# A change to a kernel

A Trainium2 kernel in raw Bass. Each change is traced through the code before it is run; then its result is given, and at the end why.

## The inputs

From the reference program:

~~~python
kernel_name = 'mk_adaln_ffn_d1_seqx_r8_412954'
_drawn_inputs = setup_inputs
def setup_inputs(seed: int=0):
    np.random.seed(seed)
    _w = jnp.asarray
    def _rec_inputs():
        import jax
        import jax.numpy as jnp
        _rk = jax.random.key(seed)
        x = -7.109e-05 + 0.9999 * jax.random.normal(jax.random.fold_in(_rk, 1), (64, 32, 256), jnp.float32)
        _lenS = 32 - jax.random.randint(jax.random.fold_in(_rk, 7), (64,), 0, max(1, 32 // 4) + 1, jnp.int32)
        _lenS2 = 32 - jax.random.randint(jax.random.fold_in(_rk, 8), (64,), 0, max(1, 32 // 4) + 1, jnp.int32)
        itok_B_1_198 = jax.random.randint(jax.random.fold_in(_rk, 11), (64,), 1, 199, jnp.int32)
        return (x, itok_B_1_198)
    x, itok_B_1_198 = _rec_inputs()
    def _L0_cond_setup():
        import jax, jax.numpy as jnp
        import numpy as np
        B, C, T = (128, 32, 256)
        S, D = (200, 32)
        key = jax.random.key(seed)
        k1, k2, k3 = jax.random.split(key, 3)
        x = jax.random.normal(k1, (B, C, T), dtype=jnp.float32)
        conditions = jax.random.randint(k2, (B,), 0, S, dtype=jnp.int64)
        weights = jax.random.normal(k3, (S, C, D), dtype=jnp.float32) / jnp.sqrt(jnp.float32(C))
        return {'x': x, 'conditions': conditions, 'weights': weights}
    _L0_cond_all = _L0_cond_setup()
    _L0_cond_in = {k: v for k, v in _L0_cond_all.items() if k in ('weights',)}
    del _L0_cond_all
    def _L0_ffn_setup():
        import jax, jax.numpy as jnp
        import numpy as np
        H = 256
        I = 176
        E = 8
        K = 2
        B, S = (2, 256)
        key = jax.random.key(seed)
        k0, k1, k2, k3, k4 = jax.random.split(key, 5)
        scale = 1.0 / np.sqrt(H)
        x = jax.random.normal(k0, (B, S, H), dtype=jnp.float32)
        Wr = jax.random.normal(k1, (H, E), dtype=jnp.float32) * scale
        Wg = jax.random.normal(k2, (E, H, I), dtype=jnp.float32) * scale
        Wu = jax.random.normal(k3, (E, H, I), dtype=jnp.float32) * scale
        Wd = jax.random.normal(k4, (E, I, H), dtype=jnp.float32) * (1.0 / np.sqrt(I))
        return {'x': x, 'Wr': Wr, 'Wg': Wg, 'Wu': Wu, 'Wd': Wd}
    _L0_ffn_all = _L0_ffn_setup()
    _L0_ffn_in = {k: v for k, v in _L0_ffn_all.items() if k in ('Wr', 'Wg', 'Wu', 'Wd')}
    del _L0_ffn_all
    return {'x': x, 'itok_B_1_198': itok_B_1_198, 'L0_cond_weights': _L0_cond_in['weights'], 'L0_ffn_Wr': _L0_ffn_in['Wr'], 'L0_ffn_Wg': _L0_ffn_in['Wg'], 'L0_ffn_Wu': _L0_ffn_in['Wu'], 'L0_ffn_Wd': _L0_ffn_in['Wd']}
def setup_inputs(seed=0):
    import zlib
    import numpy as np
    out = dict(_drawn_inputs(seed))
    spreads = {}
    factors = {}
    for name, (base, spread) in spreads.items():
        noise = np.random.default_rng([zlib.crc32(name.encode()), seed]).standard_normal(out[name].shape)
        drawn = base * np.exp(spread * noise) if base else spread * noise
        out[name] = jnp.asarray(drawn.astype(out[name].dtype))
    for name, factor in factors.items():
        out[name] = (out[name] * factor).astype(out[name].dtype)
    return out
~~~

## The kernel

This version passes the check below. Lines that stand in the diff are not repeated here, as marked.

~~~python
from contextlib import ExitStack
import concourse.bass as bass
from concourse import mybir
ALU = mybir.AluOpType
ACT = mybir.ActivationFunctionType
AX_X = mybir.AxisListType.X
F32 = mybir.dt.float32
F32R = mybir.dt.float32r
I32 = mybir.dt.int32
P = 128
DMA = 16
def adaln_ffn_kernel(nc, x, token_id, cond_w, w_router, w_gate, w_up, w_down, out):
    B, C, H = x.shape
    S, _, D = cond_w.shape
    E, _, I = w_gate.shape
    TOK = B * D
    F = E * I
    FT = F // P
    KT = H // P
    NT = 512
    CH = TOK // NT
    G = TOK // P
    GC = NT // P
    Q = P // C
    assert C == D == 32 and F % P == 0 and H % P == 0 and TOK % NT == 0 and E == 8
    WP = 4
    EP = E // WP
    PF = EP * I
    STAGE = 3
    DT = 3
    DP = -(-FT // DT)
# ... lines 32 to 40 stand in the diff
    comb_rows = comb_dram.rearrange("(e g) p -> e (g p)", e=E)
    expert_rows = []
    for j in range(FT):
        rows = []
        for e in range(j * P // I, (j * P + P - 1) // I + 1):
            rows.append((e, max(e * I - j * P, 0), min((e + 1) * I - j * P, P)))
        expert_rows.append(rows)
    def piece_of(j):
        return (j * P + P - 1) // PF
# ... lines 50 to 66 stand in the diff
        wr_stage = sb("wr_stage", [P, KT, E])
        wr_parts = sb("wr_parts", [P, KT, 2 * E], F32R)
        gu_stage = sb("gu_stage", [P, STAGE, 2, KT, PF])
        d_stage = sb("d_stage", [P, DSTAGE, DT, H])
        wg_hi = sb("wg_hi", [P, KT, F], F32R)
        wg_lo = sb("wg_lo", [P, KT, F], F32R)
        wu_hi = sb("wu_hi", [P, KT, F], F32R)
        wu_lo = sb("wu_lo", [P, KT, F], F32R)
        wd_hi = sb("wd_hi", [P, FT, H], F32R)
        wd_lo = sb("wd_lo", [P, FT, H], F32R)
        ident = sb("ident", [P, P])
        rank = sb("rank", [P, E])
        logit = sb("logit", [P, G, 2 * E])
        prob = sb("prob", [P, G, E])
        pick = sb("pick", [P, G, E])
        first = sb("first", [P, G, E])
        left = sb("left", [P, G, E])
        best = sb("best", [P, 6, G])
# ... lines 85 to 114 stand in the diff
        wr_hi_done = sem("wr_hi_done")
        wr_done = sem("wr_done")
        gu_hi_done = sem("gu_hi_done")
        gu_lo_done = sem("gu_lo_done")
# ... lines 119 to 124 stand in the diff
        comb_t_ready = sem("comb_t_ready")
        comb_t_done = sem("comb_t_done")
        gate_ready = sem("gate_ready")
        up_ready = sem("up_ready")
        silu_done = sem("silu_done")
        su_done = sem("su_done")
        hid_done = sem("hid_done")
# ... lines 132 to 137 stand in the diff
        def dist(slot_of, j):
            d = 1
            while slot_of((j - d) % FT) != slot_of(j):
                d += 1
            return d
        def bank_of(j):
            return 2 if j == FT - 1 else j % 2
        def wait_tile(eng, semaphore, c, j):
            if isinstance(c, int):
# ... lines 147 to 157 stand in the diff
                             ).then_inc(x_in[c], DMA)
            def load_gate_up(w):
                if w >= STAGE:
                    sp.wait_ge(gu_hi_done, w - STAGE + 1)
                    sp.wait_ge(gu_lo_done, w - STAGE + 1)
                for n, src in enumerate((w_gate, w_up)):
                    for k in range(KT):
                        dst = gu_stage[:, w % STAGE, n, k, :].rearrange("p (e i) -> p e i", e=EP)
                        sp.dma_start(dst, src[w * EP:(w + 1) * EP, k * P:(k + 1) * P, :]
                                     .rearrange("e p i -> p e i")).then_inc(gu_in[w], DMA)
            def load_down(w):
                if w >= DSTAGE:
                    sp.wait_ge(d_hi_done, w - DSTAGE + 1)
                    sp.wait_ge(d_lo_done, w - DSTAGE + 1)
                n = min(DT, FT - w * DT)
                sp.dma_start(d_stage[:, w % DSTAGE, 0:n, :], wd_v[:, w * DT:w * DT + n, :]
                             ).then_inc(d_in[w], DMA)
            load_gate_up(0)
            load_down(0)
            load_gate_up(1)
            load_gate_up(2)
            load_down(1)
            def broadcast_comb(c, j):
                for e, lo, hi in expert_rows[j]:
                    sp.dma_start(comb_bc[lo:hi, j, :],
                                 comb_rows[e:e + 1, bass.ts(c, NT)].broadcast_to((hi - lo, NT))
                                 ).then_inc(comb_in[j], DMA)
            sp.wait_ge(comb_t_done, 1)
            sp.dma_start(comb_dram, comb_t[:, :]).then_inc(comb_out, DMA)
            sp.wait_ge(comb_out, DMA)
            for j in range(FT):
                broadcast_comb(0, j)
            load_gate_up(3)
            load_down(2)
            load_down(3)
            with sp.Fori(1, CH) as c:
                for j in range(FT):
                    wait_tile(sp, hid_done, c - 1, j)
# ... lines 196 to 215 stand in the diff
                    s = slice(w * PF, (w + 1) * PF)
                    last = pool.tensor_tensor(lo[:, :, s], gu_stage[:, w % STAGE, n, :, :],
                                              hi[:, :, s].bitcast(F32), ALU.subtract)
                last.then_inc(gu_lo_done, 1)
            def low_parts_down(w):
                n = min(DT, FT - w * DT)
                pool.wait_ge(d_hi_done, w + 1)
                s = slice(w * DT, w * DT + n)
                pool.tensor_tensor(wd_lo[:, s, :], d_stage[:, w % DSTAGE, 0:n, :],
                                   wd_hi[:, s, :].bitcast(F32), ALU.subtract).then_inc(d_lo_done, 1)
            for w in range(WP):
                low_parts_gate_up(w)
# ... lines 228 to 240 stand in the diff
                    last = act.activation(hi[:, :, w * PF:(w + 1) * PF], gu_stage[:, w % STAGE, n, :, :],
                                          ACT.Copy)
                last.then_inc(gu_hi_done, 1)
            def high_parts_down(w):
                n = min(DT, FT - w * DT)
# ... lines 246 to 289 stand in the diff
                    activate(c, j)
                    if j == LAG:
# ... lines 292 to 319 stand in the diff
            def low_parts_z(n):
# ... lines 321 to 341 stand in the diff
                instruction.then_inc(route, 1)
                dve.wait_ge(route, step[0])
# ... lines 344 to 355 stand in the diff
            def take_best(of, value, mask):
                routed(dve.reduce_max(best[:, value, :], of, AX_X))
                routed(dve.tensor_tensor(pick[:, :, :], of, per_token(value), ALU.is_equal))
                routed(dve.tensor_tensor(pick[:, :, :], pick[:, :, :], rank_v, ALU.mult))
# ... lines 360 to 407 stand in the diff
                    g = c * GC + i
                    last = pe.matmul(z_bank[n % 4][:, i * P:(i + 1) * P], x_sb[:, g, k * P:(k + 1) * P],
                                     cond_diag[:, g, :, :].rearrange("p q d -> p (q d)"),
                                     start=True, stop=True)
                last.then_inc(z_ready, 1)
            pe.wait_ge(wr_done, 1)
            for g in range(G):
                if g % GC == 0:
# ... lines 416 to 422 stand in the diff
                parts = [(w, z, k) for k in range(KT) for w, z in ((w_hi, z_hi), (w_lo, z_hi), (w_hi, z_lo))]
                for m, (w, z, k) in enumerate(parts):
                    last = pe.matmul(bank_ap, w(k), z_at(z, k), start=(m == 0), stop=(m == len(parts) - 1))
                last.then_inc(done, 1)
            def gate_up(c, j):
# ... lines 428 to 439 stand in the diff
                if j == 0 and not (isinstance(c, int) and c == 0):
                    pe.wait_ge(out_t_done, KT * c)
                for k in range(KT):
                    hs = slice(k * P, (k + 1) * P)
# ... lines 444 to 478 stand in the diff
                    gate_up(c, j)
                    if j < LAG:
                        down(c - 1, FT - LAG + j)
                    else:
                        down(c, j - LAG)
                    if j == 3:
                        transpose_out(c - 1)
            for j in range(FT - LAG, FT):
                down(CH - 1, j)
            transpose_out(CH - 1)
def kernel(x, itok_B_1_198, L0_cond_weights, L0_ffn_Wr, L0_ffn_Wg, L0_ffn_Wu, L0_ffn_Wd):
    import numpy as np
    import concourse.bacc as bacc
    from concourse.bass_utils import run_bass_kernel_spmd
    nc = bacc.Bacc("TRN2", target_bir_lowering=False, num_devices=1)
    inputs = dict(x=x, token_id=itok_B_1_198, cond_w=L0_cond_weights, w_router=L0_ffn_Wr,
                  w_gate=L0_ffn_Wg, w_up=L0_ffn_Wu, w_down=L0_ffn_Wd)
    arrays, args = {}, []
    for name, value in inputs.items():
        a = np.ascontiguousarray(value)
        arrays[name] = a
        args.append(nc.dram_tensor(name, a.shape, mybir.dt.from_np(a.dtype), kind="ExternalInput").ap())
    args.append(nc.dram_tensor("out", arrays["x"].shape, F32, kind="ExternalOutput").ap())
    adaln_ffn_kernel(nc, *args)
    result = run_bass_kernel_spmd(nc, [arrays], core_ids=[0])
    return result.results[0]["out"]
~~~

## The check

Each version is built for the chip and then run in the instruction-level simulator with its race detector on. The run must end, and the outputs must be finite and agree with the reference within bounds. A version can fail by a data race, a semaphore race, a deadlock, NaN or inf, wrong values, a read of memory that it has not written, or a refusal by the build. The simulator fills memory that was never written with NaN and refuses most reads of bytes that still belong to an earlier tile.

## Change 1, to the kernel above

~~~diff
--- before.py
+++ after.py
@@ -32,9 +32,10 @@
     DSTAGE = 2
     HS = 4
     LAG = 2
+    LAG0 = 4
     x_v = x.rearrange("(g q) c t -> (q c) g t", q=Q)
     out_v = out.rearrange("(g q) c t -> (q c) g t", q=Q)
-    cond_rows = cond_w.rearrange("s c d -> (s c) d")
+    cond_rows = cond_w.rearrange("s c d -> s (c d)")
     wr_v = w_router.rearrange("(k p) e -> p k e", p=P)
     wd_v = w_down.rearrange("e i h -> (e i) h").rearrange("(j p) h -> p j h", p=P)
     comb_dram = nc.dram_tensor("comb_dram", [E * G, P], F32, kind="Internal").ap()
@@ -50,17 +51,13 @@
     with ExitStack() as ctx:
         def sb(name, shape, dt=F32):
             return ctx.enter_context(nc.sbuf_tensor(name, shape, dt))
-        def bank(name):
-            return ctx.enter_context(nc.psum_tensor(name, [P, NT], F32))
+        def two_banks(name):
+            return ctx.enter_context(nc.psum_tensor(name, [P, 2, NT], F32))
         def sem(name):
             return ctx.enter_context(nc.semaphore(name))
         x_sb = sb("x_sb", [P, G, H])
-        ids = sb("ids", [P, B], I32)
-        ids_f = sb("ids_f", [P, B])
-        chan = sb("chan", [P, 1], I32)
-        chan_f = sb("chan_f", [P, 1])
-        row_idx = sb("row_idx", [P, G], I32)
-        cond_sb = sb("cond_sb", [P, G, D])
+        ids = sb("ids", [B, 1], I32)
+        row_idx = sb("row_idx", [B, 1], I32)
         cond_diag = sb("cond_diag", [P, G, Q, D])
         z_hi = sb("z_hi", [P, KT, TOK], F32R)
         z_lo = sb("z_lo", [P, KT, TOK], F32R)
@@ -85,30 +82,41 @@
         comb = sb("comb", [P, E, G])
         comb_t = sb("comb_t", [P, P])
         comb_bc = sb("comb_bc", [P, FT, NT])
+        cond_sb = comb_bc[0:B, 0:2, :].rearrange("b s n -> b (s n)")
+        cond_dc = comb_bc[0:B, 2:4, :].rearrange("b s (d c) -> b (s d) c", c=C)
         silu_g = sb("silu_g", [P, 2, NT])
-        hid = sb("hid", [P, 2, NT])
+        hid = sb("hid", [P, HS, NT])
         hid_hi = sb("hid_hi", [P, HS, NT], F32R)
         hid_lo = sb("hid_lo", [P, HS, NT], F32R)
         out_t = sb("out_t", [P, KT, NT])
-        ps_g = [bank("ps_g0"), bank("ps_g1")]
-        ps_u = [bank("ps_u0"), bank("ps_u1")]
-        ps_o = [bank("ps_o0"), bank("ps_o1")]
-        ps_s = [bank("ps_s0"), bank("ps_s1")]
-        gate_bank = [ps_s[0] if j == FT - 1 else ps_g[j % 2] for j in range(FT)]
-        up_bank = [ps_s[1] if j == FT - 1 else ps_u[j % 2] for j in range(FT)]
-        z_bank = [ps_g[0], ps_g[1], ps_u[0], ps_u[1]]
+        ps_g = two_banks("ps_g")
+        ps_u = two_banks("ps_u")
+        ps_o = two_banks("ps_o")
+        ps_s = two_banks("ps_s")
+        gate_bank = [ps_s[:, 0, :] if j == FT - 1 else ps_g[:, j % 2, :] for j in range(FT)]
+        up_bank = [ps_s[:, 1, :] if j == FT - 1 else ps_u[:, j % 2, :] for j in range(FT)]
+        z_bank = [ps_g[:, 0, :], ps_g[:, 1, :], ps_u[:, 0, :], ps_u[:, 1, :]]
+        logit_bank = ps_s[:, 0, 0:G * 2 * E]
+        comb_bank = ps_s[:, 1, 0:P]
+        tr_view = ps_s[:, :, :].rearrange("p b (g k t) -> p b g k t", g=2, k=KT)
+        M = D // Q
+        cond_t = ps_o[:, 0, :].rearrange("p (m b) -> p m b", m=M)
         ids_in = sem("ids_in")
         x_in = [sem(f"x_in{c}") for c in range(CH)]
         wr_in = sem("wr_in")
         gu_in = [sem(f"gu_in{w}") for w in range(WP)]
         d_in = [sem(f"d_in{w}") for w in range(DP)]
-        cond_in = [sem(f"cond_in{c}") for c in range(CH)]
+        cond_in = sem("cond_in")
         comb_out = sem("comb_out")
         comb_in = [sem(f"comb_in{j}") for j in range(FT)]
         stored = sem("stored")
         consts = sem("consts")
-        idx_step = sem("idx_step")
-        diag_done = sem("diag_done")
+        idx_done = sem("idx_done")
+        dc_act = sem("dc_act")
+        dc_dve = sem("dc_dve")
+        cond_t_ready = sem("cond_t_ready")
+        diag_act = sem("diag_act")
+        diag_dve = sem("diag_dve")
         z_ready = sem("z_ready")
         z_hi_done = sem("z_hi_done")
         z_lo_done = sem("z_lo_done")
@@ -119,6 +127,7 @@
         d_hi_done = sem("d_hi_done")
         d_lo_done = sem("d_lo_done")
         logit_ready = sem("logit_ready")
+        logit_done = sem("logit_done")
         route = sem("route")
         exp_done = sem("exp_done")
         comb_ready = sem("comb_ready")
@@ -132,6 +141,7 @@
         hi_done = sem("hi_done")
         lo_done = sem("lo_done")
         down_done = sem("down_done")
+        sum_ready = sem("sum_ready")
         out_t_done = sem("out_t_done")
         tr_ready = sem("tr_ready")
         add_done = sem("add_done")
@@ -147,11 +157,22 @@
                 if c * FT + j + 1 <= 0:
                     return
             eng.wait_ge(semaphore, c * FT + (j + 1))
+        ACT_R = 1
+        def columns_first(copy, half, *how):
+            ds = slice(half * D // 2, (half + 1) * D // 2)
+            src = cond_sb[:, :].rearrange("b (c d) -> b d c", c=C)[:, ds, :]
+            return copy(cond_dc[:, ds, :], src, *how)
+        def diagonal_blocks(copy, rs, *how):
+            for q in range(Q):
+                for r in rs:
+                    src = cond_t[r * C:(r + 1) * C, :, :].rearrange("c m (g q) -> c q g m", q=Q)
+                    dst = cond_diag[q * C:(q + 1) * C, :, q, :].rearrange("c g (m r) -> c r g m", r=Q)
+                    last = copy(dst[:, r, :, :], src[:, q, :, :], *how)
+            return last
         block = ctx.enter_context(nc.Block())
         @block.sync
         def _(sp):
-            sp.dma_start(ids[:, :], token_id.rearrange("(a b) -> a b", a=1).broadcast_to((P, B))
-                         ).then_inc(ids_in, DMA)
+            sp.dma_start(ids[:, :], token_id.rearrange("(b a) -> b a", a=1)).then_inc(ids_in, DMA)
             sp.dma_start(wr_stage[:, :, :], wr_v).then_inc(wr_in, DMA)
             for c in range(CH):
                 sp.dma_start(x_sb[:, c * GC:(c + 1) * GC, :], x_v[:, c * GC:(c + 1) * GC, :]
@@ -196,20 +217,18 @@
                     broadcast_comb(c, j)
         @block.gpsimd
         def _(pool):
-            pool.iota(chan[:, :], pattern=[[0, 1]], base=0, channel_multiplier=1).then_inc(consts, 1)
+            pool.memset(ident[:, :], 0.0).then_inc(consts, 1)
+            pool.wait_ge(consts, 1)
+            pool.affine_select(out=ident[:, :], in_=ident[:, :], compare_op=ALU.not_equal, fill=1.0,
+                               base=0, pattern=[[-1, P]], channel_multiplier=1).then_inc(consts, 1)
+            pool.wait_ge(idx_done, 1)
+            pool.indirect_dma_start(
+                out=cond_sb[:, :], out_offset=None, in_=cond_rows,
+                in_offset=bass.IndirectOffsetOnAxis(ap=row_idx[:, 0:1], axis=0),
+            ).then_inc(cond_in, DMA)
             pool.memset(cond_diag[:, :, :, :], 0.0).then_inc(consts, 1)
-            pool.memset(ident[:, :], 0.0).then_inc(consts, 1)
             for e in range(E):
                 pool.memset(rank[:, e:e + 1], float(E - e)).then_inc(consts, 1)
-            pool.wait_ge(idx_step, 5)
-            for g in range(G):
-                pool.indirect_dma_start(
-                    out=cond_sb[:, g, :], out_offset=None, in_=cond_rows,
-                    in_offset=bass.IndirectOffsetOnAxis(ap=row_idx[:, g:g + 1], axis=0),
-                ).then_inc(cond_in[g // GC], DMA)
-            pool.wait_ge(consts, 3)
-            pool.affine_select(out=ident[:, :], in_=ident[:, :], compare_op=ALU.not_equal, fill=1.0,
-                               base=0, pattern=[[-1, P]], channel_multiplier=1).then_inc(consts, 1)
             def low_parts_gate_up(w):
                 pool.wait_ge(gu_hi_done, w + 1)
                 for n, (hi, lo) in enumerate(((wg_hi, wg_lo), (wu_hi, wu_lo))):
@@ -228,13 +247,6 @@
                 low_parts_down(w)
         @block.scalar
         def _(act):
-            act.wait_ge(wr_in, DMA)
-            act.activation(wr_parts[:, :, 0:E], wr_stage[:, :, :], ACT.Copy).then_inc(wr_hi_done, 1)
-            for n in range(CH * KT):
-                c, k = divmod(n, KT)
-                act.wait_ge(z_ready, n + 1)
-                act.activation(z_hi[:, k, c * NT:(c + 1) * NT], z_bank[n % 4][:, :], ACT.Copy
-                               ).then_inc(z_hi_done, 1)
             def high_parts_gate_up(w):
                 act.wait_ge(gu_in[w], 2 * KT * DMA)
                 for n, hi in enumerate((wg_hi, wu_hi)):
@@ -246,44 +258,61 @@
                 act.wait_ge(d_in[w], DMA)
                 act.activation(wd_hi[:, w * DT:w * DT + n, :], d_stage[:, w % DSTAGE, 0:n, :],
                                ACT.Copy).then_inc(d_hi_done, 1)
-            high_parts_gate_up(0)
+            act.wait_ge(wr_in, DMA)
+            act.activation(wr_parts[:, :, 0:E], wr_stage[:, :, :], ACT.Copy).then_inc(wr_hi_done, 1)
+            act.wait_ge(cond_in, DMA)
+            columns_first(act.activation, 0, ACT.Copy).then_inc(dc_act, 1)
+            act.wait_ge(consts, 3)
+            act.wait_ge(cond_t_ready, 1)
+            diagonal_blocks(act.activation, range(ACT_R), ACT.Copy).then_inc(diag_act, 1)
+            for n in range(CH * KT):
+                c, k = divmod(n, KT)
+                act.wait_ge(z_ready, n + 1)
+                act.activation(z_hi[:, k, c * NT:(c + 1) * NT], z_bank[n % 4], ACT.Copy
+                               ).then_inc(z_hi_done, 1)
+                if n == 3:
+                    high_parts_gate_up(0)
             act.wait_ge(logit_ready, 1)
-            act.activation(logit[:, :, :], ps_s[0][:, 0:G * 2 * E].rearrange("p (g e) -> p g e", g=G),
-                           ACT.Copy).then_inc(exp_done, 1)
-            high_parts_down(0)
+            act.activation(logit[:, :, :], logit_bank.rearrange("p (g e) -> p g e", g=G), ACT.Copy
+                           ).then_inc(logit_done, 1)
+            high_parts_gate_up(1)
             act.wait_ge(route, 3)
             act.activation(prob[:, :, :], left[:, :, :], ACT.Exp).then_inc(exp_done, 1)
-            high_parts_gate_up(1)
-            act.wait_ge(comb_t_ready, 1)
-            act.activation(comb_t[:, :], ps_s[1][:, 0:P], ACT.Copy).then_inc(comb_t_done, 1)
+            high_parts_down(0)
             def activate(c, j):
                 wait_tile(act, gate_ready, c, j)
                 wait_tile(act, su_done, c, j - dist(lambda i: i % 2, j))
-                act.activation(silu_g[:, j % 2, :], gate_bank[j][:, :], ACT.Silu).then_inc(silu_done, 1)
+                act.activation(silu_g[:, j % 2, :], gate_bank[j], ACT.Silu).then_inc(silu_done, 1)
             def split_high(c, j):
                 wait_tile(act, hid_done, c, j)
                 wait_tile(act, down_done, c, j - dist(lambda i: i % HS, j))
-                act.activation(hid_hi[:, j % HS, :], hid[:, j % 2, :], ACT.Copy).then_inc(hi_done, 1)
+                act.activation(hid_hi[:, j % HS, :], hid[:, j % HS, :], ACT.Copy).then_inc(hi_done, 1)
             def evacuate(c):
-                wait_tile(act, down_done, c, FT - 1)
-                act.wait_ge(tr_ready, 2 * c) if not isinstance(c, int) or c > 0 else None
+                if not isinstance(c, int) or c > 0:
+                    act.wait_ge(tr_ready, KT * c)
                 for k in range(KT):
-                    act.activation(out_t[:, k, :], ps_o[k][:, :], ACT.Copy).then_inc(out_t_done, 1)
-            def store(c):
-                act.wait_ge(add_done, 2 * c + 2)
-                act.dma_start(out_v[:, bass.ts(c, GC), :], x_sb[:, bass.ts(c, GC), :]).then_inc(stored, DMA)
+                    if k < KT - 1:
+                        act.wait_ge(sum_ready, (KT - 1) * c + (k + 1))
+                    else:
+                        wait_tile(act, down_done, c, FT - 1)
+                    act.activation(out_t[:, k, :], ps_o[:, k, :], ACT.Copy).then_inc(out_t_done, 1)
+            for j in range(LAG0):
+                activate(0, j)
+                if j == 1:
+                    high_parts_gate_up(2)
+                if j == 2:
+                    high_parts_down(1)
+            act.wait_ge(comb_t_ready, 1)
+            act.activation(comb_t[:, :], comb_bank, ACT.Copy).then_inc(comb_t_done, 1)
             for j in range(FT):
-                activate(0, j)
                 split_high(0, j)
-                if j == 0:
-                    high_parts_gate_up(2)
+                if j + LAG0 < FT:
+                    activate(0, j + LAG0)
                 if j == 1:
-                    high_parts_down(1)
-                if j == 3:
                     high_parts_gate_up(3)
+                if j == 2:
+                    high_parts_down(2)
                 if j == 4:
-                    high_parts_down(2)
-                if j == 6:
                     high_parts_down(3)
             with act.Fori(1, CH) as c:
                 for j in range(FT):
@@ -292,28 +321,20 @@
                         evacuate(c - 1)
                     split_high(c, j)
                     if j == 6:
-                        store(c - 1)
+                        act.wait_ge(add_done, KT * c)
+                        act.dma_start(out_v[:, bass.ds((c - 1) * GC, GC), :],
+                                      x_sb[:, bass.ds((c - 1) * GC, GC), :]).then_inc(stored, DMA)
             evacuate(CH - 1)
-            store(CH - 1)
-            act.wait_ge(stored, CH * DMA)
+            for k in range(KT):
+                act.wait_ge(add_done, KT * (CH - 1) + k + 1)
+                at = slice((CH - 1) * GC, CH * GC), slice(k * P, (k + 1) * P)
+                act.dma_start(out_v[:, at[0], at[1]], x_sb[:, at[0], at[1]]).then_inc(stored, DMA)
+            act.wait_ge(stored, (CH - 1 + KT) * DMA)
         @block.vector
         def _(dve):
             dve.wait_ge(ids_in, DMA)
-            dve.tensor_scalar(ids_f[:, :], ids[:, :], 0.0, float(S - 1), ALU.max, ALU.min).then_inc(idx_step, 1)
-            dve.wait_ge(consts, 1)
-            dve.tensor_copy(chan_f[:, :], chan[:, :]).then_inc(idx_step, 1)
-            dve.wait_ge(idx_step, 2)
-            for q in range(1, Q):
-                s = slice(q * C, (q + 1) * C)
-                last = dve.tensor_scalar(chan_f[s, :], chan_f[s, :], float(-q * C), None, ALU.add)
-            last.then_inc(idx_step, 1)
-            dve.wait_ge(idx_step, 3)
-            ids_v = ids_f[:, :].rearrange("p (g q) -> p q g", q=Q)
-            for q in range(Q):
-                s = slice(q * C, (q + 1) * C)
-                last = dve.tensor_scalar(row_idx[s, :], ids_v[s, q, :], float(C), chan_f[s, 0:1],
-                                         ALU.mult, ALU.add)
-            last.then_inc(idx_step, 2)
+            dve.tensor_scalar(row_idx[:, :], ids[:, :], 0.0, float(S - 1), ALU.max, ALU.min
+                              ).then_inc(idx_done, 1)
             dve.wait_ge(wr_hi_done, 1)
             dve.tensor_tensor(wr_parts[:, :, E:2 * E], wr_stage[:, :, :],
                               wr_parts[:, :, 0:E].bitcast(F32), ALU.subtract).then_inc(wr_done, 1)
@@ -321,21 +342,29 @@
                 c, k = divmod(n, KT)
                 s = slice(c * NT, (c + 1) * NT)
                 dve.wait_ge(z_hi_done, n + 1)
-                dve.tensor_tensor(z_lo[:, k, s], z_bank[n % 4][:, :], z_hi[:, k, s].bitcast(F32),
+                dve.tensor_tensor(z_lo[:, k, s], z_bank[n % 4], z_hi[:, k, s].bitcast(F32),
                                   ALU.subtract).then_inc(z_lo_done, 1)
-            dve.wait_ge(consts, 2)
-            for c in range(CH):
-                dve.wait_ge(cond_in[c], GC * DMA)
-                gs = slice(c * GC, (c + 1) * GC)
-                for q in range(Q):
-                    s = slice(q * C, (q + 1) * C)
-                    last = dve.tensor_copy(cond_diag[s, gs, q, :], cond_sb[s, gs, :])
-                last.then_inc(diag_done, 1)
-                if c > 0:
-                    for k in range(KT):
-                        low_parts_z((c - 1) * KT + k)
-            for k in range(KT):
-                low_parts_z((CH - 1) * KT + k)
+            dve.wait_ge(cond_in, DMA)
+            columns_first(dve.tensor_copy, 1).then_inc(dc_dve, 1)
+            dve.wait_ge(consts, 3)
+            dve.wait_ge(cond_t_ready, 1)
+            diagonal_blocks(dve.tensor_copy, range(ACT_R, Q)).then_inc(diag_dve, 1)
+            for n in range(CH * KT):
+                low_parts_z(n)
+            def gated(c, j):
+                t = hid[:, j % HS, :]
+                wait_tile(dve, silu_done, c, j)
+                wait_tile(dve, up_ready, c, j)
+                wait_tile(dve, lo_done, c, j - dist(lambda i: i % HS, j))
+                dve.tensor_tensor(t, up_bank[j], silu_g[:, j % 2, :], ALU.mult).then_inc(su_done, 1)
+            def combined(c, j):
+                t = hid[:, j % HS, :]
+                wait_tile(dve, su_done, c, j)
+                dve.wait_ge(comb_in[j], (c + 1) * (DMA * len(expert_rows[j])))
+                dve.tensor_tensor(t, t, comb_bc[:, j, :], ALU.mult).then_inc(hid_done, 1)
+                wait_tile(dve, hi_done, c, j)
+                dve.tensor_tensor(hid_lo[:, j % HS, :], t, hid_hi[:, j % HS, :].bitcast(F32),
+                                  ALU.subtract).then_inc(lo_done, 1)
             step = [0]
             def routed(instruction):
                 step[0] += 1
@@ -344,12 +373,12 @@
             def per_token(n):
                 return best[:, n, :].unsqueeze(2).broadcast_to((P, G, E))
             rank_v = rank[:, :].unsqueeze(1).broadcast_to((P, G, E))
-            dve.wait_ge(exp_done, 1)
+            dve.wait_ge(logit_done, 1)
             dve.wait_ge(consts, 3 + E)
             routed(dve.tensor_tensor(prob[:, :, :], logit[:, :, 0:E], logit[:, :, E:2 * E], ALU.add))
             routed(dve.reduce_max(best[:, 0, :], prob[:, :, :], AX_X))
             routed(dve.tensor_tensor(left[:, :, :], prob[:, :, :], per_token(0), ALU.subtract))
-            dve.wait_ge(exp_done, 2)
+            dve.wait_ge(exp_done, 1)
             routed(dve.reduce_sum(best[:, 1, :], prob[:, :, :], AX_X))
             routed(dve.reciprocal(best[:, 2, :], best[:, 1, :]))
             routed(dve.tensor_tensor(prob[:, :, :], prob[:, :, :], per_token(2), ALU.mult))
@@ -360,48 +389,51 @@
                 routed(dve.reduce_max(best[:, 5, :], pick[:, :, :], AX_X))
                 routed(dve.tensor_tensor(mask, pick[:, :, :], per_token(5), ALU.is_equal))
             take_best(prob[:, :, :], 3, first[:, :, :])
+            gated(0, 0)
             routed(dve.scalar_tensor_tensor(left[:, :, :], first[:, :, :], -2.0, prob[:, :, :],
                                             ALU.mult, ALU.add))
             take_best(left[:, :, :], 4, pick[:, :, :])
+            gated(0, 1)
             routed(dve.tensor_tensor(first[:, :, :], first[:, :, :], pick[:, :, :], ALU.add))
             routed(dve.tensor_tensor(best[:, 5, :], best[:, 3, :], best[:, 4, :], ALU.add))
             routed(dve.reciprocal(best[:, 5, :], best[:, 5, :]))
             routed(dve.tensor_tensor(first[:, :, :], first[:, :, :], prob[:, :, :], ALU.mult))
             dve.tensor_tensor(comb[:, :, :].rearrange("p e g -> p g e"), first[:, :, :], per_token(5),
                               ALU.mult).then_inc(comb_ready, 1)
-            def hidden(c, j):
-                t = hid[:, j % 2, :]
-                wait_tile(dve, silu_done, c, j)
-                wait_tile(dve, up_ready, c, j)
-                wait_tile(dve, lo_done, c, j - dist(lambda i: i % 2, j))
-                dve.tensor_tensor(t, up_bank[j][:, :], silu_g[:, j % 2, :], ALU.mult).then_inc(su_done, 1)
-                wait_tile(dve, su_done, c, j)
-                dve.wait_ge(comb_in[j], (c + 1) * (DMA * len(expert_rows[j])))
-                dve.tensor_tensor(t, t, comb_bc[:, j, :], ALU.mult).then_inc(hid_done, 1)
-                wait_tile(dve, hi_done, c, j)
-                dve.tensor_tensor(hid_lo[:, j % HS, :], t, hid_hi[:, j % HS, :].bitcast(F32),
-                                  ALU.subtract).then_inc(lo_done, 1)
             def add_x(c):
-                for b in range(2):
-                    dve.wait_ge(tr_ready, 2 * c + (b + 1))
-                    g = x_sb[:, bass.ds(c * GC + 2 * b, 2), :]
-                    dve.tensor_tensor(g, ps_s[b][:, :].rearrange("p (g t) -> p g t", g=2), g,
+                for k in range(KT):
+                    dve.wait_ge(tr_ready, KT * c + (k + 1))
+                    at = x_sb[:, bass.ds(c * GC, GC), k * P:(k + 1) * P]
+                    dve.tensor_tensor(at, tr_view[:, :, :, k, :].rearrange("p b g t -> p (b g) t"), at,
                                       ALU.add).then_inc(add_done, 1)
+            for j in range(2, LAG0):
+                gated(0, j)
             for j in range(FT):
-                hidden(0, j)
+                combined(0, j)
+                if j + LAG0 < FT:
+                    gated(0, j + LAG0)
             with dve.Fori(1, CH) as c:
                 for j in range(FT):
-                    hidden(c, j)
+                    gated(c, j)
+                    combined(c, j)
                     if j == 4:
                         add_x(c - 1)
             add_x(CH - 1)
         @block.tensor
         def _(pe):
+            pe.wait_ge(consts, 2)
+            pe.wait_ge(dc_act, 1)
+            pe.wait_ge(dc_dve, 1)
+            for m in range(M):
+                last = pe.matmul(cond_t[:, m, :], cond_dc[:, m * Q:(m + 1) * Q, :].rearrange("b r c -> b (r c)"),
+                                 ident[0:B, 0:B], start=True, stop=True)
+            last.then_inc(cond_t_ready, 1)
+            pe.wait_ge(diag_act, 1)
+            pe.wait_ge(diag_dve, 1)
             for n in range(CH * KT):
                 c, k = divmod(n, KT)
                 if k == 0:
                     pe.wait_ge(x_in[c], DMA)
-                    pe.wait_ge(diag_done, c + 1)
                 if n >= 4:
                     pe.wait_ge(z_lo_done, n - 3)
                 for i in range(GC):
@@ -416,7 +448,7 @@
                     pe.wait_ge(z_lo_done, KT * (g // GC + 1))
                 parts = [(z, k) for z in (z_hi, z_lo) for k in range(KT)]
                 for m, (z, k) in enumerate(parts):
-                    last = pe.matmul(ps_s[0][:, g * 2 * E:(g + 1) * 2 * E], z[:, k, g * P:(g + 1) * P],
+                    last = pe.matmul(logit_bank[:, g * 2 * E:(g + 1) * 2 * E], z[:, k, g * P:(g + 1) * P],
                                      wr_parts[:, k, :], start=(m == 0), stop=(m == len(parts) - 1))
             last.then_inc(logit_ready, 1)
             def product(bank_ap, w_hi, w_lo, z_at, done):
@@ -428,12 +460,12 @@
                 fs = slice(j * P, (j + 1) * P)
                 back = dist(bank_of, j)
                 if j == FT - 1 and not (isinstance(c, int) and c == 0):
-                    pe.wait_ge(add_done, 2 * c)
+                    pe.wait_ge(add_done, KT * c)
                 wait_tile(pe, silu_done, c, j - back)
-                product(gate_bank[j][:, :], lambda k: wg_hi[:, k, fs], lambda k: wg_lo[:, k, fs],
+                product(gate_bank[j], lambda k: wg_hi[:, k, fs], lambda k: wg_lo[:, k, fs],
                         lambda z, k: z[:, k, bass.ts(c, NT)], gate_ready)
                 wait_tile(pe, su_done, c, j - back)
-                product(up_bank[j][:, :], lambda k: wu_hi[:, k, fs], lambda k: wu_lo[:, k, fs],
+                product(up_bank[j], lambda k: wu_hi[:, k, fs], lambda k: wu_lo[:, k, fs],
                         lambda z, k: z[:, k, bass.ts(c, NT)], up_ready)
             def down(c, j):
                 wait_tile(pe, hi_done, c, j)
@@ -444,35 +476,37 @@
                     for w, h, m in ((wd_hi, hid_hi, 0), (wd_lo, hid_hi, 1), (wd_hi, hid_lo, 2)):
                         if k == 0 and m == 2:
                             wait_tile(pe, lo_done, c, j)
-                        last = pe.matmul(ps_o[k][:, :], w[:, j, hs], h[:, j % HS, :],
+                        last = pe.matmul(ps_o[:, k, :], w[:, j, hs], h[:, j % HS, :],
                                          start=(j == 0 and m == 0), stop=(j == FT - 1 and m == 2))
+                    if j == FT - 1 and k < KT - 1:
+                        last.then_inc(sum_ready, 1)
                 last.then_inc(down_done, 1)
             def transpose_out(c):
                 wait_tile(pe, su_done, c, FT - 1)
-                pe.wait_ge(out_t_done, KT * (c + 1))
-                for i in range(GC):
-                    for k in range(KT):
-                        at = (i % 2) * H + k * P
-                        last = pe.transpose(ps_s[i // 2][:, at:at + P], out_t[:, k, i * P:(i + 1) * P],
+                for k in range(KT):
+                    pe.wait_ge(out_t_done, KT * c + (k + 1))
+                    for i in range(GC):
+                        last = pe.transpose(tr_view[:, i // 2, i % 2, k, :], out_t[:, k, i * P:(i + 1) * P],
                                             ident[:, :])
-                    if i % 2:
-                        last.then_inc(tr_ready, 1)
+                    last.then_inc(tr_ready, 1)
+            done = 0
             for j in range(FT):
                 if j == 0 or piece_of(j) != piece_of(j - 1):
                     pe.wait_ge(gu_lo_done, piece_of(j) + 1)
-                if j == LAG:
+                if j == LAG0 - 1:
                     pe.wait_ge(comb_ready, 1)
-                    pe.wait_ge(consts, 4 + E)
-                    pe.transpose(ps_s[1][:, 0:P], comb[:, :, :].rearrange("p e g -> p (e g)"),
-                                 ident[:, :]).then_inc(comb_t_ready, 1)
+                    pe.transpose(comb_bank, comb[:, :, :].rearrange("p e g -> p (e g)"), ident[:, :]
+                                 ).then_inc(comb_t_ready, 1)
                 if j == FT - 1:
-                    pe.wait_ge(exp_done, 1)
+                    pe.wait_ge(logit_done, 1)
                     pe.wait_ge(comb_t_done, 1)
                 gate_up(0, j)
-                if j >= LAG:
-                    if (j - LAG) % DT == 0:
-                        pe.wait_ge(d_lo_done, (j - LAG) // DT + 1)
-                    down(0, j - LAG)
+                upto = max(j - LAG0 + 1, 2 * (j + 1) - FT - LAG)
+                for i in range(done, upto):
+                    if i % DT == 0:
+                        pe.wait_ge(d_lo_done, i // DT + 1)
+                    down(0, i)
+                done = max(done, upto)
             pe.wait_ge(d_lo_done, DP)
             with pe.Fori(1, CH) as c:
                 for j in range(FT):
~~~

### Trace

1. Hunks in order.
- `LAG0 = 4`; `cond_rows` becomes [200, 1024].
- `two_banks` makes [128, 2, 512] PSUM tensors; `ids`, `row_idx` become [64, 1].
- `cond_sb`, `cond_dc` alias `comb_bc` slots 0-1 and 2-3; `hid` gets 4 slots; views `logit_bank`, `comb_bank`, `tr_view`, `cond_t`; new semaphores `idx_done`, `dc_act`, `dc_dve`, `cond_t_ready`, `diag_act`, `diag_dve`; then `logit_done`, `sum_ready`.
- Helpers `columns_first`, `diagonal_blocks`; `ids` DMA unbroadcast.
- GpSimd: `ident` first, one gather, `consts` recounted.
- ScalarE: cond copies, reordered weight copies, chunk 0 lagged, `evacuate` and the last store split by k.
- VectorE: index clamp, cond copies, `hidden` split into `gated` and `combined`, `add_x` by k.
- TensorE: cond matmuls, `transpose_out` by k, new chunk-0 schedule.

2. Sizes: B=64, C=D=32, H=256, TOK=2048, F=1408, FT=11, KT=2, CH=4, G=16, GC=4, Q=4, M=8, PF=352, DP=4. PSUM: four tensors of two banks, all 8. SBUF: `hid` grows 4096 bytes; `ids`, `ids_f`, `cond_sb` and the others give back about 2.6 KiB, so growth is small.

3. `consts`. Increments: `ident` memset (1), `affine_select` (2, after waiting 1), `cond_diag` memset (3), eight `rank` memsets (11). TensorE waits 2, the copies into `cond_diag` wait 3, routing waits `3 + E` = 11, the total. Can 2 or 3 be met by later memsets? They are issued after `affine_select` with only `pool.wait_ge(idx_done, 1)` and the gather between. The Trainium skill, GPSIMD Engine Reference, says each core takes instructions in order and an instruction completes when all eight are done. Every core finishes its share of the earlier instruction first, so the counts name the intended writers.

4. Gather. `row_idx` is clamped to 0..199, and `idx_done` 1 precedes the gather of 64 rows of 1024 floats into `cond_sb` [64, 1024]. ScalarE and VectorE each wait `cond_in` 16, then write d 0-15 and d 16-31 of `cond_dc`: disjoint SBUF bytes. TensorE waits `dc_act`, `dc_dve`. Matmul m takes lhsT [64, 128] and `ident[0:64, 0:64]`, giving `cond_t[r*32+c, m, b]` = w[id b, c, 4m+r]; 8×64 = 512 columns, one bank, single-matmul groups. `diagonal_blocks` writes `cond_diag[q*32+c, g, q, 4m+r]` from b = 4g+q, matching `x_v`'s `(g q)`. The values agree.

5. Is the alias on `comb_bc` overwritten early? The first broadcast follows `sp.wait_ge(comb_t_done, 1)`, which follows `comb_t_ready`, a transpose issued after the cond matmuls; those followed `dc_act` and `dc_dve`. All alias readers are complete by that chain.

6. The two readers of `cond_t`. `cond_t = ps_o[:, 0, :]` is one bank. ScalarE:
`act.wait_ge(cond_t_ready, 1)`, `diagonal_blocks(act.activation, range(ACT_R), ACT.Copy)`: r=0, four reads of partitions 0-31.
VectorE: `dve.wait_ge(cond_t_ready, 1)`, `range(ACT_R, Q)`: r=1,2,3, twelve reads of partitions 32-63, 64-95, 96-127. Both are released by one increment and neither waits on the other, so they read one bank together. Is that a collision? The Trainium skill, PSUM — Partial Sum Buffer, says reads against reads collide on one bank and quadrant, and that pairs on different quadrants of one bank ran clean. ScalarE holds quadrant 0, VectorE quadrants 1-3; `src = cond_t[r * C:(r + 1) * C, :, :]` with C=32 separates them. Destinations differ by r within each `(m r)` run: interleaved but disjoint elements. Each copy has one PSUM input, and all starts are multiples of 32. `ps_o` bank 0 is next written by `down(0, 0)`, after `pe.wait_ge(diag_act, 1)` and `diag_dve`.

7. z phase. `high_parts_gate_up(0)` at n=3 needs only `gu_in[0]`. `z_lo` reads wait `z_hi_done`; bank reuse waits `z_lo_done` n-3. `gate_up(0,0)` reuses `ps_g` after the router's `z_lo_done` 8.

8. `ps_s` in chunk 0. `logit_bank` (bank 0) is read by ScalarE after `logit_ready`; `comb_bank` (bank 1) is written after `comb_ready` and read after `comb_t_ready`. Tile 10 overwrites both after `logit_done` 1 and `comb_t_done` 1. `exp_done` now has one increment, waited at 1.

9. Chunk-0 progress. TensorE: `upto` for j=3..10 is 0,1,2,3,4,5,7,9, leaving 9 and 10 for the loop as LAG=2 expects. `gate_up(0,0)`, `(0,1)` need `gu_lo_done` 1; j=2 has `piece_of` 383//352=1, supplied by `high_parts_gate_up(1)`. `gate_up(0,2)` needs `silu_done` 1 and `su_done` 1: `gated(0,0)` sits mid-routing after `exp_done`, and ScalarE runs Exp before `activate(0,0)`. `activate(0,2)` waits `su_done` 1; `activate(0,3)` waits `gate_ready` 4, which follows `comb_ready` and needs `silu_done` 2, `su_done` 2 from `gated(0,1)`, issued before `comb_ready`. The `comb_t` copy follows. `d_in[1]` and `gu_in[2]` are loaded before the sync queue waits. No cycle here.

10. Main chunk-0 loop. `combined(0,0)` waits `comb_in[0]`, raises `hid_done` 1, waits `hi_done` 1; `split_high(0,0)` supplies it. `gated(0,4)` waits `lo_done` 1 (slot 0, distance 4). `gate_up(0,4)` needs `silu_done` 3, `su_done` 3: met. `split_high(0,4)` waits `down_done` 1, issued after `gate_up(0,4)`. `gate_up(0,5)` needs piece 2; `gate_up(0,8)` piece 3, copied at ScalarE j=1, before `activate(0,6)`. `down(0,3)`, `down(0,6)` need `d_lo_done` 2 and 3; the GpSimd order of `low_parts_down` after line 228 is partly left out, and the printed part puts the four gate/up pieces first, all reachable by ScalarE j=1. `down(0,7)`, `down(0,8)` need `hi_done` 8, 9: `split_high(0,7)` follows `activate(0,10)`, which needs only `gate_ready` 11; `gated(0,10)` needs `up_ready` 11. Both precede those downs.

11. Slot distances across chunks. HS=4, FT=11: j=0 (slot 0) finds tile 8, distance 3; j=1 tile 9; j=2 tile 10; j=3 tile 7, distance 7. `lo_done` for that tile follows its `hi_done`, so both readers of `hid` are done before `gated` rewrites it. The in-place multiply waits `su_done`; the subtract waits `hi_done`, which follows `hid_done`.

12. `evacuate`. `sum_ready` rises once per chunk, on the last k=0 matmul of tile 10; wait c+1 matches. ScalarE then reads `ps_o` bank 0 while k=1 matmuls write bank 1. `tr_ready` ≥ 2c frees `out_t`. `down(c,0)` waits `out_t_done` 2c.

13. `transpose_out` against `add_x`. `tr_view` is [p, b, g, k, t]; column = g·256 + k·128. For k=0, i=0..3 write bank 0 columns 0-127, 256-383 and bank 1 likewise, then `tr_ready` = 2c+1. For k=1 the only wait is
`pe.wait_ge(out_t_done, KT * c + (k + 1))`,
and the writes go to columns 128-255, 384-511 of both banks, all 128 partitions. `add_x` k=0 waits `tr_ready` 2c+1 and reads `tr_view[:, :, :, 0, :]`: both banks, all quadrants. Is the read ordered with the k=1 writes? No wait on `add_done` stands between k=0 and k=1, and VectorE does not wait 2c+2 first. The earlier code signalled per finished bank (`if i % 2`), so reader and writer were in different banks. The PSUM page says a different address in the same bank and quadrant still collides. For c=0..2 `add_x` comes after `combined(c+1, 4)`, which needs `gate_up(c+1,4)`, issued after `transpose_out(c)` at j=3; matmuls complete in order, so that closes. For c=3, `add_x(3)` follows `combined(3,10)` directly: VectorE sits at `tr_ready` 7, and TensorE's k=1 transposes start on `out_t_done` 8. Nothing orders them: a TensorE write and a VectorE read share both banks of `ps_s`.

14. Stores. `add_done` reaches 2c, then 7 and 8; `stored` totals 5×16 = 80. `(b g)` merges with strides 512 and 256, a legal view.

15. Weighing. Steps 9-12 show no deadlock or miscounted wait, and step 6 closes on quadrants. The unordered bank sharing of step 13 stands in the last chunk on every schedule, with disjoint bytes, so the values alone would not show it. The forecast is a PSUM bank conflict on `ps_s`, reported as a data race.

Verdict before the run: it fails with a data race (chance of passing: 17 in 100).

### Result

The version failed with a data race.

~~~text
PsumBankConflict: PSUM bank conflict (core 0): DVE READ(ps_s) and the earlier PE WRITE(ps_s) both use PSUM bank 6, partitions 0-31, and nothing orders them: the earlier instruction is PE instruction #927 and engine DVE is only synchronized with PE instructions through #925.
Prior Instruction I-1544 :  PE Matmult out=[dt.float32@ps_s_set+384:[[1024, 128], [1, 128]]] in=[dt.float32@ident_set:[[128, 128], [1, 128]], dt.float32@out_t_set+640:[[1024, 128], [1, 128]]] start_tensor_calc=True stop_tensor_calc=True is_transpose=True tile_size=(128, 128) tile_position=(0, 0) 
Current Instruction I-843 : DVE TensorTensor wait:S[tr_ready]>=7 out=[dt.float32@x_sb_set+3072:[[4096, 128], [256, 4], [1, 128]]] in=[dt.float32@ps_s_set:[[1024, 128], [256, 4], [1, 128]], dt.float32@x_sb_set+3072:[[4096, 128], [256, 4], [1, 128]]] op=AluOpType.add  update:S[add_done]++1
~~~

## Trying a fix

Step 13 found it: the DVE add at `tr_ready` 7 meets the PE transpose to `ps_s` 384 (k=1, i=1), both in bank 6. Bytes already differ; `tr_view` must give each k its own bank, preserving the split by k that a wait would serialize.

~~~diff
--- before.py
+++ after.py
@@ -99,5 +99,5 @@
         logit_bank = ps_s[:, 0, 0:G * 2 * E]
         comb_bank = ps_s[:, 1, 0:P]
-        tr_view = ps_s[:, :, :].rearrange("p b (g k t) -> p b g k t", g=2, k=KT)
+        tr_view = ps_s[:, :, :].rearrange("p k (b g t) -> p b g k t", b=2, g=2)
         M = D // Q
         cond_t = ps_o[:, 0, :].rearrange("p (m b) -> p m b", m=M)
~~~

All k=0 transposes and their add use bank 0 of `ps_s`; k=1 uses bank 1. The merged `(b g)` has strides 256 and 128, still legal, and groups keep their order. Tile 10 still waits `add_done` 2c, covering both adds, before it rewrites either bank. Semaphore counts and space do not change. The remaining risk is a fault in the two final stores, whose k columns of `x_sb` are disjoint. Chance of passing: 91 in 100.

The patched version passed the check.

The patched version passed, so the simulator finds no unordered bank sharing left in the last chunk; it was not run on a chip. The patch cures the fault: the k=0 add and the k=1 transposes stay free to overlap, now in separate banks, and no wait is added. It gives up no part of the change. The feared fault in the two final stores did not show.

## Why change 1 failed

The deciding rule is from the Trainium skill, PSUM — Partial Sum Buffer: two engines on one bank and quadrant collide whatever the address, so disjoint columns do not help. In the earlier kernel `if i % 2` raised `tr_ready` only for a finished bank, and `add_x` read that bank alone. By that page a chip would raise `PSUM_COLLISION` and could read wrong data where the two overlap in time (not run).

The trace in hindsight. The forecast before the run was right, and step 13 decided it. Step 10 is false about GpSimd: line 228, `low_parts_down(w)`, stands in the diff inside `for w in range(WP):`, so each down piece follows its gate/up piece, and the low part of gate/up piece 3 waits for `high_parts_down(2)` at ScalarE j=2, not j=1. Its conclusion holds, since `activate(0,8)`, ScalarE's first wait on `gate_up(0,8)`, comes at j=4. The step also says that `activate(0,10)` needs only `gate_ready` 11, but it waits for `su_done` 9 too, which `gated(0,8)` supplies. The patched version changes only the line of `tr_view`, so its pass settles in the simulator step 6 (ScalarE and VectorE on different quadrants of `cond_t`), the alias of step 5 and the chunk-0 progress of steps 9 and 10; it settles nothing about the chip.

To carry over. When a change splits a PSUM producer and its consumer along a new index so that they overlap, work out which banks and quadrants each piece touches: unless a wait orders the two, the piece being read must not share a bank and quadrant with the piece still being written, even at disjoint columns. Check the last chunk apart, since earlier chunks may be ordered only by other work between them.
